# A change to a kernel

A Trainium2 kernel in raw Bass. Each change is traced through the code before it is run; then its result is given, and at the end why.

## The inputs

From the reference program:

~~~python
kernel_name = 'mk_cond_resid_d2_seqx_r4_254f24'
~~~

The reference program's inputs, by name, type and shape:

~~~text
x: float32 [32, 256, 256]
cond_1024: float32 [32, 256]
L0_cond_weight_matrix: float32 [512, 256]
L0_cond_W_proj: float32 [256, 256]
L0_cond_b_proj: float32 [256]
L1_cond_Wq1: float32 [256, 256]
L1_cond_bq1: float32 [256]
L1_cond_Wq2: float32 [256, 256]
L1_cond_bq2: float32 [256]
L1_cond_Wk1: float32 [256, 256]
L1_cond_bk1: float32 [256]
L1_cond_Wk2: float32 [256, 256]
L1_cond_bk2: float32 [256]
L1_cond_Wv: float32 [512, 256]
L1_cond_bv: float32 [256]
L1_cond_alpha: float32 []
~~~

## The kernel

This version passes the check below.

~~~python
from contextlib import ExitStack
import concourse.bass as bass
from concourse import mybir
ALU = mybir.AluOpType
ACT = mybir.ActivationFunctionType
AX = mybir.AxisListType
F32 = mybir.dt.float32
F32R = mybir.dt.float32r
P = 128
def build(nc, x_columns, we_rows, wu_rows, wp_rows, wq1_rows, wk1_rows, wq2_columns, wk2_columns, wv1_rows, wv2_rows,
          cond_columns, bias_columns, alpha, out):
    B, _, DT, S = x_columns.shape
    D = DT * P
    ST = S // P
    SCALE = float(D) ** -0.5
    assert DT == 2 and ST == 2 and B >= 8
    BROW = {n: i for i, n in enumerate(("bp", "bq1", "bk1", "bq2", "bk2", "bv"))}
    VN = D + 2
    NX, NO, NP, NV = 4, 3, 3, 3
    with ExitStack() as ctx:
        def sb(name, shape, dt=F32):
            return ctx.enter_context(nc.sbuf_tensor(name, shape, dt))
        def ps(name, shape):
            return ctx.enter_context(nc.psum_tensor(name, shape, F32))
        def sem(name):
            return ctx.enter_context(nc.semaphore(name))
        we_in = sb("we_in", [P, DT, D])
        wu_in = sb("wu_in", [P, DT, D])
        wp_in = sb("wp_in", [P, DT, D])
        wq1_in = sb("wq1_in", [P, DT, D])
        wk1_in = sb("wk1_in", [P, DT, D])
        wq2T_in = sb("wq2T_in", [P, DT, D])
        wk2T_in = sb("wk2T_in", [P, DT, D + 1])
        wv1_in = sb("wv1_in", [P, DT, D])
        wv2_in = sb("wv2_in", [P, DT, D])
        alpha_in = sb("alpha_in", [P, 1])
        condT = sb("condT", [P, DT, B])
        biasT = sb("biasT", [P, DT, len(BROW)])
        ident = sb("ident", [P, P])
        ones = sb("ones", [P, P])
        zeros = sb("zeros", [P, DT, S])
        warm = sb("warm", [P, 2])
        w_h = sb("w_h", [P, DT, D], F32R)
        w_l = sb("w_l", [P, DT, D], F32R)
        h_h = sb("h_h", [P, DT, D], F32R)
        h_l = sb("h_l", [P, DT, D], F32R)
        wv_h = sb("wv_h", [P, DT, VN], F32R)
        wv_l = sb("wv_l", [P, DT, VN], F32R)
        uT = sb("uT", [P, DT, B])
        rT = sb("rT", [P, DT, B])
        h0T = sb("h0T", [P, DT])
        q1T = sb("q1T", [P, DT, B])
        heads = sb("heads", [P, DT, B])
        bb = sb("bb", [P, DT, 1])
        cT = sb("cT", [P, DT, B])
        rowT = sb("rowT", [P, DT, B])
        c0_col = sb("c0_col", [P, 1])
        a1_neg = sb("a1_neg", [P, B])
        a1_diff = sb("a1_diff", [P, B])
        a1_exp = sb("a1_exp", [P, B])
        a1_sum = sb("a1_sum", [P, B])
        a1_rec = sb("a1_rec", [P, B])
        alpha_p1 = sb("alpha_p1", [P, B])
        neg_alpha_p1 = sb("neg_alpha_p1", [P, B])
        a_row_sum = sb("a_row_sum", [P, B])
        x_col = sb("x_col", [P, NX, DT, S])
        x_h = sb("x_h", [P, 2, DT, S], F32R)
        x_l = sb("x_l", [P, 2, DT, S], F32R)
        x1_h = sb("x1_h", [P, 2, DT, S], F32R)
        x1_l = sb("x1_l", [P, 2, DT, S], F32R)
        t_h = sb("t_h", [P, 2, DT, S], F32R)
        t_l = sb("t_l", [P, 2, DT, S], F32R)
        v_h = sb("v_h", [P, NV, ST, D], F32R)
        v_l = sb("v_l", [P, NV, ST, D], F32R)
        neg_max = sb("neg_max", [P, ST])
        neg_top = sb("neg_top", [P, ST])
        exp_bias = sb("exp_bias", [P, ST])
        e_nat = sb("e_nat", [P, ST, S])
        den = sb("den", [P, ST])
        r_den = sb("r_den", [P, ST])
        a_nat = sb("a_nat", [P, ST, S])
        a_h = sb("a_h", [P, 2, ST, S], F32R)
        a_l = sb("a_l", [P, 2, ST, S], F32R)
        o_sb = sb("o_sb", [P, NO, DT, S])
        o_ps = ps("o_ps", [P, NP, DT, S])
        t_ps = ps("t_ps", [P, DT, S])
        s_ps = ps("s_ps", [P, ST, S])
        at_ps = ps("at_ps", [P, ST, S])
        v_ps = ps("v_ps", [P, ST, 512])
        ld = {n: sem("ld_" + n) for n in ("we", "wu", "wp", "wq1", "wk1", "wq2", "wk2", "wv1", "wv2", "cond", "bias", "alpha")}
        x_loaded = [sem(f"x_loaded{n}") for n in range(NX)]
        o_stored = [sem(f"o_stored{n}") for n in range(NO)]
        ident_zero = sem("ident_zero")
        ident_made = sem("ident_made")
        ones_made = sem("ones_made")
        zeros_made = sem("zeros_made")
        pad_made = sem("pad_made")
        prep_pe = {n: sem("pe_" + n) for n in ("u", "r", "h", "h0", "heads", "sums")}
        prep_sb = {n: sem("sb_" + n) for n in ("w", "wh", "wl", "u", "r", "hh", "hl", "bb", "h0", "c0", "vh", "vl", "w2h", "w2l", "q1", "heads",
                                               "a1_neg", "sums", "a1_exp", "a1_sum", "a1_rec", "alpha_p1", "p1_columns", "a_row_sum",
                                               "c", "c_scaled", "rowT")}
        xh_done, xs_done = sem("xh_done"), sem("xs_done")
        x1_done, x1h_done, x1l_done = sem("x1_done"), sem("x1h_done"), sem("x1l_done")
        t_done, th_done, tl_done = sem("t_done"), sem("th_done"), sem("tl_done")
        v_done, vh_done, vl_done = sem("v_done"), sem("vh_done"), sem("vl_done")
        s_done, max_done, top_done, bias_done = sem("s_done"), sem("max_done"), sem("top_done"), sem("bias_done")
        e_done, rden_done, a_done = sem("e_done"), sem("rden_done"), sem("a_done")
        at_done, ah_done, al_done = sem("at_done"), sem("ah_done"), sem("al_done")
        av_done, o_done = sem("av_done"), sem("o_done")
        def pieces(bank):
            flat = bank.rearrange("p t n -> p (t n)")
            return [flat[:, n:n + DT * B].rearrange("p (t b) -> p t b", t=DT) for n in range(0, 512, DT * B)]
        u_ps = pieces(s_ps[:])[0]
        r_ps, q1_ps, k1_ps, c_ps = pieces(at_ps[:])[:4]
        sums_ps = at_ps[:].rearrange("p t n -> p (t n)")[:, 8 * B:9 * B]
        h0_ps = t_ps[:, :, 0:1]
        c0_ps = t_ps[:, 0, 1:2]
        def bias_of(name, t):
            return biasT[:, t, BROW[name]:BROW[name] + 1]
        block = ctx.enter_context(nc.Block())
        WARM_UP = 14
        @block.sync
        def _(sp):
            def load(j):
                if j >= NX:
                    sp.wait_ge(xs_done, j - NX + 1)
                sp.dma_start(x_col[:, j % NX], x_columns[j]).then_inc(x_loaded[j % NX], 16)
            load(0)
            sp.dma_start(we_in[:], we_rows).then_inc(ld["we"], 16)
            sp.dma_start(wk2T_in[:], wk2_columns).then_inc(ld["wk2"], 16)
            sp.dma_start(wq2T_in[:], wq2_columns).then_inc(ld["wq2"], 16)
            load(1)
            sp.dma_start(wv2_in[:], wv2_rows).then_inc(ld["wv2"], 16)
            sp.dma_start(wq1_in[:], wq1_rows).then_inc(ld["wq1"], 16)
            sp.dma_start(wk1_in[:], wk1_rows).then_inc(ld["wk1"], 16)
            load(2)
            sp.dma_start(wv1_in[:], wv1_rows).then_inc(ld["wv1"], 16)
            sp.dma_start(alpha_in[:], alpha.rearrange("(a n) -> a n", a=1).to_broadcast([P, 1])).then_inc(ld["alpha"], 16)
            load(3)
            for j in range(B):
                if j + NX < B:
                    load(j + NX)
                sp.wait_ge(o_done, j + 1)
                sp.dma_start(out[j], o_sb[:, j % NO]).then_inc(o_stored[j % NO], 16)
            for n in range(NO):
                sp.wait_ge(o_stored[n], 16 * len(range(n, B, NO)))
        @block.gpsimd
        def _(pool):
            nc.gpsimd.memset(ident[:], 0.0).then_inc(ident_zero, 1)
            pool.wait_ge(ident_zero, 1)
            nc.gpsimd.affine_select(out=ident[:], in_=ident[:], compare_op=ALU.not_equal, fill=1.0,
                                    base=0, pattern=[[-1, P]], channel_multiplier=1).then_inc(ident_made, 1)
            nc.gpsimd.memset(zeros[:], 0.0).then_inc(zeros_made, 1)
            nc.gpsimd.memset(ones[:], 1.0).then_inc(ones_made, 1)
            pool.wait_ge(zeros_made, 1)
            for j in range(B):
                pool.wait_ge(x_loaded[j % NX], 16 * (j // NX + 1))
                if j >= 2:
                    pool.wait_ge(x1_done, j - 1)
                nc.gpsimd.tensor_tensor(x_h[:, j % 2], x_col[:, j % NX], zeros[:], ALU.add).then_inc(xh_done, 1)
                pool.wait_ge(xh_done, j + 1)
                nc.gpsimd.tensor_tensor(x_l[:, j % 2], x_col[:, j % NX], x_h[:, j % 2].bitcast(F32), ALU.subtract).then_inc(xs_done, 1)
                if j == 0:
                    nc.gpsimd.memset(wv_h[:, :, D:VN].bitcast(F32), 0.0)
                    nc.gpsimd.memset(wv_l[:, :, D:VN].bitcast(F32), 0.0).then_inc(pad_made, 1)
        @block.tensor
        def _(pe):
            mm = nc.tensor.matmul
            def vector_product(dst, w, vT):
                for t in range(DT):
                    for c in range(DT):
                        last = mm(dst[:, t, :], w[:, c, t * P:(t + 1) * P], vT[:, c, :], start=(c == 0), stop=(c == DT - 1))
                return last
            def split_product(dst, terms, start=True):
                for n, (l, r) in enumerate(terms):
                    last = mm(dst, l, r, start=(start and n == 0), stop=(n == len(terms) - 1), skip_group_check=True)
                return last
            def rows_of_x1(i):
                n = i % 2
                for t in range(DT):
                    c0 = slice(t * P, (t + 1) * P)
                    last = split_product(o_ps[:, i % NP, t, :],
                                         [(w_h[:, c, c0], x_h[:, n, c, :]) for c in range(DT)]
                                         + [(w_l[:, c, c0], x_h[:, n, c, :]) for c in range(DT)]
                                         + [(w_h[:, c, c0], x_l[:, n, c, :]) for c in range(DT)], start=(t == 0))
                last.then_inc(x1_done, 1)
            def queries(i):
                n = i % 2
                for e in range(DT):
                    c0 = slice(e * P, (e + 1) * P)
                    last = split_product(t_ps[:, e, :],
                                         [(h_h[:, c, c0], x1_h[:, n, c, :]) for c in range(DT)]
                                         + [(h_l[:, c, c0], x1_h[:, n, c, :]) for c in range(DT)]
                                         + [(h_h[:, c, c0], x1_l[:, n, c, :]) for c in range(DT)])
                last.then_inc(t_done, 1)
            def values(i):
                n = i % 2
                for k in range(ST):
                    c0 = slice(k * P, (k + 1) * P)
                    last = split_product(v_ps[:, k, 0:VN],
                                         [(x1_h[:, n, c, c0], wv_h[:, c, :]) for c in range(DT)]
                                         + [(x1_h[:, n, c, c0], wv_l[:, c, :]) for c in range(DT)]
                                         + [(x1_l[:, n, c, c0], wv_h[:, c, :]) for c in range(DT)])
                last.then_inc(v_done, 1)
            def scores(i):
                n = i % 2
                pe.wait_ge(th_done, i + 1)
                for s in range(ST):
                    c0 = slice(s * P, (s + 1) * P)
                    split_product(s_ps[:, s, :],
                                  [(t_h[:, n, c, c0], x1_h[:, n, c, :]) for c in range(DT)]
                                  + [(t_h[:, n, c, c0], x1_l[:, n, c, :]) for c in range(DT)], start=(s == 0))
                pe.wait_ge(tl_done, i + 1)
                for s in range(ST):
                    c0 = slice(s * P, (s + 1) * P)
                    last = split_product(s_ps[:, s, :], [(t_l[:, n, c, c0], x1_h[:, n, c, :]) for c in range(DT)], start=False)
                last.then_inc(s_done, 1)
            def transposes(i):
                pe.wait_ge(al_done, i)
                pe.wait_ge(a_done, i + 1)
                for k in range(ST):
                    for s in range(ST):
                        last = nc.tensor.transpose(at_ps[:, k, s * P:(s + 1) * P], a_nat[:, s, k * P:(k + 1) * P], ident[:])
                last.then_inc(at_done, 1)
            def mix(i):
                n, m = i % 2, i % NV
                pe.wait_ge(vl_done, i + 1)
                pe.wait_ge(ah_done, i + 1)
                for t in range(DT):
                    c0 = slice(t * P, (t + 1) * P)
                    split_product(o_ps[:, i % NP, t, :],
                                  [(v_h[:, m, k, c0], a_h[:, n, k, :]) for k in range(ST)]
                                  + [(v_l[:, m, k, c0], a_h[:, n, k, :]) for k in range(ST)], start=False)
                pe.wait_ge(al_done, i + 1)
                for t in range(DT):
                    c0 = slice(t * P, (t + 1) * P)
                    last = split_product(o_ps[:, i % NP, t, :], [(v_h[:, m, k, c0], a_l[:, n, k, :]) for k in range(ST)], start=False)
                last.then_inc(av_done, 1)
            pe.wait_ge(ident_made, 1)
            for n in range(WARM_UP):
                nc.tensor.transpose(v_ps[:, 1, 0:P], ident[:], ident[:])
            pe.wait_ge(ld["cond"], 16)
            pe.wait_ge(ld["wp"], 16)
            vector_product(u_ps, wp_in, condT).then_inc(prep_pe["u"], 1)
            pe.wait_ge(prep_sb["u"], 1)
            pe.wait_ge(ld["wu"], 16)
            vector_product(r_ps, wu_in, uT).then_inc(prep_pe["r"], 1)
            pe.wait_ge(prep_sb["wh"], 1)
            pe.wait_ge(prep_sb["wl"], 1)
            pe.wait_ge(xs_done, 1)
            rows_of_x1(0)
            pe.wait_ge(ld["wq2"], 16)
            pe.wait_ge(ld["wk2"], 16)
            for t in range(DT):
                for c in range(DT):
                    last = mm(v_ps[:, t, 0:D + 1], wq2T_in[:, c, t * P:(t + 1) * P], wk2T_in[:, c, :], start=(c == 0), stop=(c == DT - 1))
                last.then_inc(prep_pe["h"], 1)
            pe.wait_ge(ld["bias"], 16)
            vector_product(h0_ps, wk2T_in, biasT[:, :, BROW["bq2"]:BROW["bq2"] + 1])
            pe.wait_ge(ones_made, 1)
            pe.wait_ge(prep_sb["bb"], 1)
            for c in range(DT):
                last = mm(c0_ps, ones[:], bb[:, c, :], start=(c == 0), stop=(c == DT - 1))
            last.then_inc(prep_pe["h0"], 1)
            pe.wait_ge(prep_sb["hh"], DT)
            pe.wait_ge(prep_sb["hl"], DT)
            pe.wait_ge(prep_sb["c0"], 1)
            pe.wait_ge(x1l_done, 1)
            queries(0)
            pe.wait_ge(xs_done, 2)
            rows_of_x1(1)
            pe.wait_ge(pad_made, 1)
            for n in ("vh", "vl", "w2h", "w2l"):
                pe.wait_ge(prep_sb[n], 1)
            values(0)
            scores(0)
            pe.wait_ge(prep_sb["r"], 1)
            pe.wait_ge(ld["wq1"], 16)
            vector_product(q1_ps, wq1_in, condT)
            pe.wait_ge(ld["wk1"], 16)
            vector_product(k1_ps, wk1_in, condT).then_inc(prep_pe["heads"], 1)
            pe.wait_ge(x1l_done, 2)
            queries(1)
            pe.wait_ge(prep_sb["heads"], 1)
            for c in range(DT):
                mm(sums_ps, ones[:], heads[:, c, :], start=(c == 0), stop=(c == DT - 1))
            pe.wait_ge(ld["wv1"], 16)
            vector_product(c_ps, wv1_in, condT).then_inc(prep_pe["sums"], 1)
            pe.wait_ge(xs_done, 3)
            rows_of_x1(2)
            pe.wait_ge(vl_done, 1)
            values(1)
            pe.wait_ge(prep_sb["c"], 1)
            transposes(0)
            for i in range(1, B - 2):
                scores(i)
                mix(i - 1)
                pe.wait_ge(x1l_done, i + 2)
                queries(i + 1)
                pe.wait_ge(xs_done, i + 3)
                pe.wait_ge(o_done, i)
                rows_of_x1(i + 2)
                pe.wait_ge(vl_done, i + 1)
                values(i + 1)
                transposes(i)
            scores(B - 2)
            pe.wait_ge(x1l_done, B)
            queries(B - 1)
            pe.wait_ge(vl_done, B - 1)
            values(B - 1)
            pe.wait_ge(e_done, B - 1)
            scores(B - 1)
            transposes(B - 2)
            mix(B - 3)
            mix(B - 2)
            transposes(B - 1)
            mix(B - 1)
        @block.scalar
        def _(act):
            copy, activation = nc.scalar.copy, nc.scalar.activation
            act.dma_start(wp_in[:], wp_rows).then_inc(ld["wp"], 16)
            act.dma_start(condT[:], cond_columns).then_inc(ld["cond"], 16)
            act.dma_start(biasT[:], bias_columns).then_inc(ld["bias"], 16)
            act.dma_start(wu_in[:], wu_rows).then_inc(ld["wu"], 16)
            act.wait_ge(ident_made, 1)
            activation(warm[:, 0:1], ident[:, 0:1], ACT.Gelu)
            act.wait_ge(prep_sb["w"], 1)
            copy(w_h[:], we_in[:]).then_inc(prep_sb["wh"], 1)
            act.wait_ge(prep_pe["u"], 1)
            act.wait_ge(ld["bias"], 16)
            for t in range(DT):
                last = activation(uT[:, t, :], u_ps[:, t, :], ACT.Gelu, bias=bias_of("bp", t))
            last.then_inc(prep_sb["u"], 1)
            activation(warm[:, 1:2], ident[:, 0:1], ACT.Exp)
            def x1_high(i):
                act.wait_ge(x1_done, i + 1)
                for t in range(DT):
                    last = activation(x1_h[:, i % 2, t, :], o_ps[:, i % NP, t, :], ACT.Identity, bias=rT[:, t, i:i + 1])
                last.then_inc(x1h_done, 1)
            def t_high(i):
                act.wait_ge(t_done, i + 1)
                for e in range(DT):
                    last = activation(t_h[:, i % 2, e, :], t_ps[:, e, :], ACT.Identity, bias=h0T[:, e:e + 1])
                last.then_inc(th_done, 1)
            def v_high(i):
                act.wait_ge(v_done, i + 1)
                copy(v_h[:, i % NV], v_ps[:, :, 0:D]).then_inc(vh_done, 1)
            def a_high(i):
                act.wait_ge(at_done, i + 1)
                copy(a_h[:, i % 2], at_ps[:]).then_inc(ah_done, 1)
            def exponent(i):
                act.wait_ge(bias_done, i + 1)
                for s in range(ST):
                    last = activation(e_nat[:, s, :], s_ps[:, s, :], ACT.Exp, bias=exp_bias[:, s:s + 1],
                                      accum_out=den[:, s:s + 1])
                last.then_inc(e_done, 1)
            def normalise(i):
                act.wait_ge(rden_done, i + 1)
                for s in range(ST):
                    last = activation(a_nat[:, s, :], e_nat[:, s, :], ACT.Identity, bias=neg_alpha_p1[:, i:i + 1],
                                      scale=r_den[:, s:s + 1])
                last.then_inc(a_done, 1)
            act.wait_ge(prep_sb["r"], 1)
            x1_high(0)
            for t in range(DT):
                act.wait_ge(prep_pe["h"], t + 1)
                activation(h_h[:, t, :], v_ps[:, t, 0:D], ACT.Copy, scale=SCALE).then_inc(prep_sb["hh"], 1)
            act.wait_ge(pad_made, 1)
            activation(wv_h[:, :, D:D + 1], v_ps[:, :, D:D + 1], ACT.Copy, scale=SCALE).then_inc(prep_sb["w2h"], 1)
            act.wait_ge(ld["wv2"], 16)
            copy(wv_h[:, :, 0:D], wv2_in[:]).then_inc(prep_sb["vh"], 1)
            act.wait_ge(prep_sb["h0"], 1)
            t_high(0)
            x1_high(1)
            v_high(0)
            exponent(0)
            t_high(1)
            act.wait_ge(prep_sb["sums"], 1)
            activation(a1_exp[:], a1_diff[:], ACT.Exp).then_inc(prep_sb["a1_exp"], 1)
            x1_high(2)
            act.wait_ge(prep_sb["p1_columns"], 1)
            normalise(0)
            for i in range(1, B - 1):
                a_high(i - 1)
                v_high(i)
                exponent(i)
                t_high(i + 1)
                normalise(i)
                if i + 2 < B:
                    x1_high(i + 2)
            v_high(B - 1)
            a_high(B - 2)
            exponent(B - 1)
            normalise(B - 1)
            a_high(B - 1)
        @block.vector
        def _(dve):
            tt, ts, stt = nc.vector.tensor_tensor, nc.vector.tensor_scalar, nc.vector.scalar_tensor_tensor
            def x1_low(i):
                dve.wait_ge(x1h_done, i + 1)
                for t in range(DT):
                    last = stt(out=x1_l[:, i % 2, t, :], in0=o_ps[:, i % NP, t, :], scalar=rT[:, t, i:i + 1],
                               in1=x1_h[:, i % 2, t, :].bitcast(F32), op0=ALU.add, op1=ALU.subtract)
                last.then_inc(x1l_done, 1)
            def t_low(i):
                dve.wait_ge(th_done, i + 1)
                for e in range(DT):
                    last = stt(out=t_l[:, i % 2, e, :], in0=t_ps[:, e, :], scalar=h0T[:, e:e + 1],
                               in1=t_h[:, i % 2, e, :].bitcast(F32), op0=ALU.add, op1=ALU.subtract)
                last.then_inc(tl_done, 1)
            def v_low(i):
                dve.wait_ge(vh_done, i + 1)
                tt(v_l[:, i % NV], v_ps[:, :, 0:D], v_h[:, i % NV].bitcast(F32), ALU.subtract).then_inc(vl_done, 1)
            def a_low(i):
                dve.wait_ge(ah_done, i + 1)
                tt(a_l[:, i % 2], at_ps[:], a_h[:, i % 2].bitcast(F32), ALU.subtract).then_inc(al_done, 1)
            def maximum(i):
                dve.wait_ge(s_done, i + 1)
                nc.vector.tensor_reduce(neg_max[:], s_ps[:], AX.X, ALU.max, negate=True).then_inc(max_done, 1)
            def exponent_bias(i):
                shift = v_ps[:, :, D:D + 1].rearrange("p s o -> p (s o)")
                dve.wait_ge(vh_done, i + 1)
                dve.wait_ge(max_done, i + 1)
                stt(out=neg_top[:], in0=neg_max[:], scalar=c0_col[:], in1=shift, op0=ALU.subtract, op1=ALU.subtract).then_inc(top_done, 1)
                dve.wait_ge(top_done, i + 1)
                stt(out=exp_bias[:], in0=neg_top[:], scalar=c0_col[:], in1=shift, op0=ALU.add, op1=ALU.add).then_inc(bias_done, 1)
            def denominator(i):
                dve.wait_ge(e_done, i + 1)
                nc.vector.reciprocal(r_den[:], den[:]).then_inc(rden_done, 1)
            def output(i):
                dve.wait_ge(av_done, i + 1)
                if i >= NO:
                    dve.wait_ge(o_stored[i % NO], 16 * (i // NO))
                tt(o_sb[:, i % NO], o_ps[:, i % NP], rowT[:, :, i:i + 1].to_broadcast([P, DT, S]), ALU.add).then_inc(o_done, 1)
            dve.wait_ge(ident_made, 1)
            dve.wait_ge(ld["we"], 16)
            for t in range(DT):
                block_t = we_in[:, t, t * P:(t + 1) * P]
                last = tt(block_t, block_t, ident[:], ALU.add)
            last.then_inc(prep_sb["w"], 1)
            dve.wait_ge(prep_sb["wh"], 1)
            tt(w_l[:], we_in[:], w_h[:].bitcast(F32), ALU.subtract).then_inc(prep_sb["wl"], 1)
            dve.wait_ge(ld["bias"], 16)
            tt(bb[:], biasT[:, :, BROW["bq2"]:BROW["bq2"] + 1], biasT[:, :, BROW["bk2"]:BROW["bk2"] + 1], ALU.mult).then_inc(prep_sb["bb"], 1)
            dve.wait_ge(prep_pe["r"], 1)
            nc.vector.tensor_copy(rT[:], r_ps).then_inc(prep_sb["r"], 1)
            x1_low(0)
            dve.wait_ge(prep_sb["hh"], DT)
            dve.wait_ge(prep_sb["w2h"], 1)
            for t in range(DT):
                stt(out=h_l[:, t, :], in0=v_ps[:, t, 0:D], scalar=SCALE, in1=h_h[:, t, :].bitcast(F32),
                    op0=ALU.mult, op1=ALU.subtract).then_inc(prep_sb["hl"], 1)
            stt(out=wv_l[:, :, D:D + 1], in0=v_ps[:, :, D:D + 1], scalar=SCALE, in1=wv_h[:, :, D:D + 1].bitcast(F32),
                op0=ALU.mult, op1=ALU.subtract).then_inc(prep_sb["w2l"], 1)
            dve.wait_ge(prep_pe["h0"], 1)
            ts(h0T[:].rearrange("p (t o) -> p t o", o=1), h0_ps, SCALE, None, ALU.mult).then_inc(prep_sb["h0"], 1)
            ts(c0_col[:], c0_ps, SCALE, None, ALU.mult).then_inc(prep_sb["c0"], 1)
            dve.wait_ge(prep_sb["vh"], 1)
            tt(wv_l[:, :, 0:D], wv2_in[:], wv_h[:, :, 0:D].bitcast(F32), ALU.subtract).then_inc(prep_sb["vl"], 1)
            t_low(0)
            x1_low(1)
            def heads_of_cond():
                dve.wait_ge(prep_pe["heads"], 1)
                for t in range(DT):
                    last = ts(q1T[:, t, :], q1_ps[:, t, :], bias_of("bq1", t), None, ALU.add)
                last.then_inc(prep_sb["q1"], 1)
                dve.wait_ge(prep_sb["q1"], 1)
                for t in range(DT):
                    last = stt(out=heads[:, t, :], in0=k1_ps[:, t, :], scalar=bias_of("bk1", t), in1=q1T[:, t, :],
                               op0=ALU.add, op1=ALU.mult)
                last.then_inc(prep_sb["heads"], 1)
            def uniform_softmax():
                dve.wait_ge(prep_pe["sums"], 1)
                ts(a1_neg[:], sums_ps, -SCALE, None, ALU.mult).then_inc(prep_sb["a1_neg"], 1)
                dve.wait_ge(prep_sb["a1_neg"], 1)
                stt(out=a1_diff[:], in0=sums_ps, scalar=SCALE, in1=a1_neg[:], op0=ALU.mult, op1=ALU.add)\
                    .then_inc(prep_sb["sums"], 1)
                for t in range(DT):
                    last = ts(cT[:, t, :], c_ps[:, t, :], bias_of("bv", t), None, ALU.add)
                last.then_inc(prep_sb["c"], 1)
            def p1_columns():
                dve.wait_ge(prep_sb["a1_exp"], 1)
                ts(a1_sum[:], a1_exp[:], float(S), None, ALU.mult).then_inc(prep_sb["a1_sum"], 1)
                dve.wait_ge(prep_sb["a1_sum"], 1)
                nc.vector.reciprocal(a1_rec[:], a1_sum[:]).then_inc(prep_sb["a1_rec"], 1)
                dve.wait_ge(prep_sb["a1_rec"], 1)
                dve.wait_ge(ld["alpha"], 16)
                stt(out=alpha_p1[:], in0=a1_exp[:], scalar=alpha_in[:], in1=a1_rec[:], op0=ALU.mult, op1=ALU.mult)\
                    .then_inc(prep_sb["alpha_p1"], 1)
                dve.wait_ge(prep_sb["alpha_p1"], 1)
                ts(neg_alpha_p1[:], alpha_p1[:], -1.0, None, ALU.mult).then_inc(prep_sb["p1_columns"], 1)
                ts(a_row_sum[:], alpha_p1[:], -float(S), 1.0, ALU.mult, ALU.add).then_inc(prep_sb["a_row_sum"], 1)
            def rows():
                dve.wait_ge(prep_sb["a_row_sum"], 1)
                dve.wait_ge(prep_sb["c"], 1)
                for t in range(DT):
                    last = tt(cT[:, t, :], cT[:, t, :], a_row_sum[:], ALU.mult)
                last.then_inc(prep_sb["c_scaled"], 1)
                dve.wait_ge(prep_sb["c_scaled"], 1)
                tt(rowT[:], cT[:], rT[:], ALU.add).then_inc(prep_sb["rowT"], 1)
            maximum(0)
            dve.wait_ge(prep_sb["c0"], 1)
            exponent_bias(0)
            v_low(0)
            heads_of_cond()
            denominator(0)
            uniform_softmax()
            t_low(1)
            p1_columns()
            x1_low(2)
            for i in range(1, B - 1):
                a_low(i - 1)
                maximum(i)
                exponent_bias(i)
                if i == 1:
                    rows()
                    dve.wait_ge(prep_sb["rowT"], 1)
                if i < B - 2:
                    output(i - 1)
                v_low(i)
                denominator(i)
                t_low(i + 1)
                if i + 2 < B:
                    x1_low(i + 2)
            v_low(B - 1)
            maximum(B - 1)
            exponent_bias(B - 1)
            a_low(B - 2)
            denominator(B - 1)
            output(B - 3)
            output(B - 2)
            a_low(B - 1)
            output(B - 1)
_BIASES = ["L0_cond_b_proj", "L1_cond_bq1", "L1_cond_bk1", "L1_cond_bq2", "L1_cond_bk2", "L1_cond_bv"]
def _rows(a):
    return a.reshape(a.shape[0] // P, P, a.shape[1]).transpose(1, 0, 2)
def _columns(a):
    return _rows(a.T)
def kernel(**inputs):
    import numpy as _np
    import concourse.bacc as _bacc
    from concourse import mybir as _mybir
    from concourse.bass_utils import run_bass_kernel_spmd as _run
    nc = _bacc.Bacc("TRN2", target_bir_lowering=False, num_devices=1)
    arrays, args = {}, []
    given = {name: _np.asarray(a) for name, a in inputs.items()}
    x = given["x"]
    b, s, d = x.shape
    wul, wv = given["L0_cond_weight_matrix"], given["L1_cond_Wv"]
    laid_out = {
        "x_columns": x.reshape(b, s, d // P, P).transpose(0, 3, 2, 1),
        "we_rows": _rows(wul[d:]),
        "wu_rows": _rows(wul[:d]),
        "wp_rows": _rows(given["L0_cond_W_proj"]),
        "wq1_rows": _rows(given["L1_cond_Wq1"]),
        "wk1_rows": _rows(given["L1_cond_Wk1"]),
        "wq2_columns": _columns(given["L1_cond_Wq2"]),
        "wk2_columns": _columns(_np.concatenate([given["L1_cond_Wk2"], given["L1_cond_bk2"][None, :]], axis=0)),
        "wv1_rows": _rows(wv[:d]),
        "wv2_rows": _rows(wv[d:]),
        "cond_columns": _columns(given["cond_1024"]),
        "bias_columns": _columns(_np.stack([given[name] for name in _BIASES])),
        "alpha": given["L1_cond_alpha"],
    }
    for name, a in laid_out.items():
        a = _np.ascontiguousarray(a)
        arrays[f"in_{name}"] = a
        args.append(nc.dram_tensor(f"in_{name}", a.shape, _mybir.dt.from_np(a.dtype), kind="ExternalInput").ap())
    out = nc.dram_tensor("out_0", (b, P, d // P, s), _mybir.dt.float32, kind="ExternalOutput").ap()
    build(nc, *args, out)
    r = _run(nc, [arrays], core_ids=[0])
    return r.results[0]["out_0"].transpose(0, 3, 2, 1).reshape(b, s, d)
~~~

## The check

Each version is built for the chip and then run in the instruction-level simulator with its race detector on. The run must end, and the outputs must be finite and agree with the reference within bounds. A version can fail by a data race, a semaphore race, a deadlock, NaN or inf, wrong values, a read of memory that it has not written, or a refusal by the build. The simulator fills memory that was never written with NaN and refuses most reads of bytes that still belong to an earlier tile.

## Change 1, to the kernel above

~~~diff
--- before.py
+++ after.py
@@ -50,8 +50,7 @@
         rT = sb("rT", [P, DT, B])
         h0T = sb("h0T", [P, DT])
         q1T = sb("q1T", [P, DT, B])
-        heads = sb("heads", [P, DT, B])
-        bb = sb("bb", [P, DT, 1])
+        heads = sb("heads", [P, DT, B + 1])
         cT = sb("cT", [P, DT, B])
         rowT = sb("rowT", [P, DT, B])
         c0_col = sb("c0_col", [P, 1])
@@ -96,7 +95,7 @@
         zeros_made = sem("zeros_made")
         pad_made = sem("pad_made")
         prep_pe = {n: sem("pe_" + n) for n in ("u", "r", "h", "h0", "heads", "sums")}
-        prep_sb = {n: sem("sb_" + n) for n in ("w", "wh", "wl", "u", "r", "hh", "hl", "bb", "h0", "c0", "vh", "vl", "w2h", "w2l", "q1", "heads",
+        prep_sb = {n: sem("sb_" + n) for n in ("w", "wh", "wl", "u", "r", "hh", "hl", "h0", "c0", "vh", "vl", "w2h", "w2l", "q1", "heads",
                                                "a1_neg", "sums", "a1_exp", "a1_sum", "a1_rec", "alpha_p1", "p1_columns", "a_row_sum",
                                                "c", "c_scaled", "rowT")}
         xh_done, xs_done = sem("xh_done"), sem("xs_done")
@@ -106,25 +105,28 @@
         s_done, max_done, top_done, bias_done = sem("s_done"), sem("max_done"), sem("top_done"), sem("bias_done")
         e_done, rden_done, a_done = sem("e_done"), sem("rden_done"), sem("a_done")
         at_done, ah_done, al_done = sem("at_done"), sem("ah_done"), sem("al_done")
+        a2_done, ah2_done = sem("a2_done"), sem("ah2_done")
         av_done, o_done = sem("av_done"), sem("o_done")
         def pieces(bank):
             flat = bank.rearrange("p t n -> p (t n)")
             return [flat[:, n:n + DT * B].rearrange("p (t b) -> p t b", t=DT) for n in range(0, 512, DT * B)]
         u_ps = pieces(s_ps[:])[0]
         r_ps, q1_ps, k1_ps, c_ps = pieces(at_ps[:])[:4]
-        sums_ps = at_ps[:].rearrange("p t n -> p (t n)")[:, 8 * B:9 * B]
-        h0_ps = t_ps[:, :, 0:1]
-        c0_ps = t_ps[:, 0, 1:2]
+        sums_ps = at_ps[:].rearrange("p t n -> p (t n)")[:, 8 * B:9 * B + 1]
+        h0_ps = pieces(s_ps[:])[1][:, :, 0:1]
+        last_ps = (at_ps[:, 0, :], t_ps[:, 0, :])
         def bias_of(name, t):
             return biasT[:, t, BROW[name]:BROW[name] + 1]
         block = ctx.enter_context(nc.Block())
-        WARM_UP = 14
+        WARM_UP = 7
         @block.sync
         def _(sp):
             def load(j):
                 if j >= NX:
                     sp.wait_ge(xs_done, j - NX + 1)
                 sp.dma_start(x_col[:, j % NX], x_columns[j]).then_inc(x_loaded[j % NX], 16)
+            sp.dma_start(wp_in[:], wp_rows).then_inc(ld["wp"], 16)
+            sp.dma_start(wu_in[:], wu_rows).then_inc(ld["wu"], 16)
             load(0)
             sp.dma_start(we_in[:], we_rows).then_inc(ld["we"], 16)
             sp.dma_start(wk2T_in[:], wk2_columns).then_inc(ld["wk2"], 16)
@@ -133,17 +135,21 @@
             sp.dma_start(wv2_in[:], wv2_rows).then_inc(ld["wv2"], 16)
             sp.dma_start(wq1_in[:], wq1_rows).then_inc(ld["wq1"], 16)
             sp.dma_start(wk1_in[:], wk1_rows).then_inc(ld["wk1"], 16)
+            sp.dma_start(wv1_in[:], wv1_rows).then_inc(ld["wv1"], 16)
             load(2)
-            sp.dma_start(wv1_in[:], wv1_rows).then_inc(ld["wv1"], 16)
             sp.dma_start(alpha_in[:], alpha.rearrange("(a n) -> a n", a=1).to_broadcast([P, 1])).then_inc(ld["alpha"], 16)
             load(3)
-            for j in range(B):
+            for j in range(B - 1):
                 if j + NX < B:
                     load(j + NX)
                 sp.wait_ge(o_done, j + 1)
                 sp.dma_start(out[j], o_sb[:, j % NO]).then_inc(o_stored[j % NO], 16)
+            for t in range(DT):
+                sp.wait_ge(o_done, B + t)
+                sp.dma_start(out[B - 1][:, t, :], o_sb[:, (B - 1) % NO, t, :]).then_inc(o_stored[(B - 1) % NO], 16)
             for n in range(NO):
-                sp.wait_ge(o_stored[n], 16 * len(range(n, B, NO)))
+                last = DT - 1 if n == (B - 1) % NO else 0
+                sp.wait_ge(o_stored[n], 16 * (len(range(n, B, NO)) + last))
         @block.gpsimd
         def _(pool):
             nc.gpsimd.memset(ident[:], 0.0).then_inc(ident_zero, 1)
@@ -179,19 +185,27 @@
                 n = i % 2
                 for t in range(DT):
                     c0 = slice(t * P, (t + 1) * P)
-                    last = split_product(o_ps[:, i % NP, t, :],
-                                         [(w_h[:, c, c0], x_h[:, n, c, :]) for c in range(DT)]
-                                         + [(w_l[:, c, c0], x_h[:, n, c, :]) for c in range(DT)]
-                                         + [(w_h[:, c, c0], x_l[:, n, c, :]) for c in range(DT)], start=(t == 0))
+                    split_product(o_ps[:, i % NP, t, :],
+                                  [(w_h[:, c, c0], x_h[:, n, c, :]) for c in range(DT)]
+                                  + [(w_h[:, c, c0], x_l[:, n, c, :]) for c in range(DT)], start=(t == 0))
+                if i == 0:
+                    pe.wait_ge(prep_sb["wl"], 1)
+                for t in range(DT):
+                    c0 = slice(t * P, (t + 1) * P)
+                    last = split_product(o_ps[:, i % NP, t, :], [(w_l[:, c, c0], x_h[:, n, c, :]) for c in range(DT)], start=False)
                 last.then_inc(x1_done, 1)
             def queries(i):
                 n = i % 2
                 for e in range(DT):
                     c0 = slice(e * P, (e + 1) * P)
-                    last = split_product(t_ps[:, e, :],
-                                         [(h_h[:, c, c0], x1_h[:, n, c, :]) for c in range(DT)]
-                                         + [(h_l[:, c, c0], x1_h[:, n, c, :]) for c in range(DT)]
-                                         + [(h_h[:, c, c0], x1_l[:, n, c, :]) for c in range(DT)])
+                    split_product(t_ps[:, e, :],
+                                  [(h_h[:, c, c0], x1_h[:, n, c, :]) for c in range(DT)]
+                                  + [(h_h[:, c, c0], x1_l[:, n, c, :]) for c in range(DT)], start=(e == 0))
+                if i == 0:
+                    pe.wait_ge(prep_sb["hl"], DT)
+                for e in range(DT):
+                    c0 = slice(e * P, (e + 1) * P)
+                    last = split_product(t_ps[:, e, :], [(h_l[:, c, c0], x1_h[:, n, c, :]) for c in range(DT)], start=False)
                 last.then_inc(t_done, 1)
             def values(i):
                 n = i % 2
@@ -222,10 +236,21 @@
                     for s in range(ST):
                         last = nc.tensor.transpose(at_ps[:, k, s * P:(s + 1) * P], a_nat[:, s, k * P:(k + 1) * P], ident[:])
                 last.then_inc(at_done, 1)
+            def last_transposes(i):
+                for s in range(ST):
+                    pe.wait_ge((a_done, a2_done)[s], (i + 1, 1)[s])
+                    for k in range(ST):
+                        last = nc.tensor.transpose(last_ps[k][:, s * P:(s + 1) * P], a_nat[:, s, k * P:(k + 1) * P], ident[:])
+                last.then_inc(at_done, 1)
+            def keep_warm(n):
+                for _ in range(n):
+                    nc.tensor.transpose(v_ps[:, 1, 0:P], ident[:], ident[:])
             def mix(i):
                 n, m = i % 2, i % NV
                 pe.wait_ge(vl_done, i + 1)
                 pe.wait_ge(ah_done, i + 1)
+                if i == B - 1:
+                    pe.wait_ge(ah2_done, 1)
                 for t in range(DT):
                     c0 = slice(t * P, (t + 1) * P)
                     split_product(o_ps[:, i % NP, t, :],
@@ -237,16 +262,16 @@
                     last = split_product(o_ps[:, i % NP, t, :], [(v_h[:, m, k, c0], a_l[:, n, k, :]) for k in range(ST)], start=False)
                 last.then_inc(av_done, 1)
             pe.wait_ge(ident_made, 1)
-            for n in range(WARM_UP):
-                nc.tensor.transpose(v_ps[:, 1, 0:P], ident[:], ident[:])
+            keep_warm(WARM_UP)
             pe.wait_ge(ld["cond"], 16)
             pe.wait_ge(ld["wp"], 16)
             vector_product(u_ps, wp_in, condT).then_inc(prep_pe["u"], 1)
+            keep_warm(3)
             pe.wait_ge(prep_sb["u"], 1)
             pe.wait_ge(ld["wu"], 16)
             vector_product(r_ps, wu_in, uT).then_inc(prep_pe["r"], 1)
+            keep_warm(5)
             pe.wait_ge(prep_sb["wh"], 1)
-            pe.wait_ge(prep_sb["wl"], 1)
             pe.wait_ge(xs_done, 1)
             rows_of_x1(0)
             pe.wait_ge(ld["wq2"], 16)
@@ -256,41 +281,36 @@
                     last = mm(v_ps[:, t, 0:D + 1], wq2T_in[:, c, t * P:(t + 1) * P], wk2T_in[:, c, :], start=(c == 0), stop=(c == DT - 1))
                 last.then_inc(prep_pe["h"], 1)
             pe.wait_ge(ld["bias"], 16)
-            vector_product(h0_ps, wk2T_in, biasT[:, :, BROW["bq2"]:BROW["bq2"] + 1])
-            pe.wait_ge(ones_made, 1)
-            pe.wait_ge(prep_sb["bb"], 1)
-            for c in range(DT):
-                last = mm(c0_ps, ones[:], bb[:, c, :], start=(c == 0), stop=(c == DT - 1))
-            last.then_inc(prep_pe["h0"], 1)
+            vector_product(h0_ps, wk2T_in, biasT[:, :, BROW["bq2"]:BROW["bq2"] + 1]).then_inc(prep_pe["h0"], 1)
             pe.wait_ge(prep_sb["hh"], DT)
-            pe.wait_ge(prep_sb["hl"], DT)
-            pe.wait_ge(prep_sb["c0"], 1)
             pe.wait_ge(x1l_done, 1)
             queries(0)
             pe.wait_ge(xs_done, 2)
             rows_of_x1(1)
+            pe.wait_ge(prep_sb["r"], 1)
+            pe.wait_ge(ld["wq1"], 16)
+            vector_product(q1_ps, wq1_in, condT)
+            pe.wait_ge(ld["wk1"], 16)
+            vector_product(k1_ps, wk1_in, condT)
+            pe.wait_ge(ld["wv1"], 16)
+            vector_product(c_ps, wv1_in, condT).then_inc(prep_pe["heads"], 1)
             pe.wait_ge(pad_made, 1)
             for n in ("vh", "vl", "w2h", "w2l"):
                 pe.wait_ge(prep_sb[n], 1)
             values(0)
+            pe.wait_ge(ones_made, 1)
+            pe.wait_ge(prep_sb["heads"], 1)
+            pe.wait_ge(prep_sb["c"], 1)
+            for c in range(DT):
+                last = mm(sums_ps, ones[:], heads[:, c, :], start=(c == 0), stop=(c == DT - 1))
+            last.then_inc(prep_pe["sums"], 1)
             scores(0)
-            pe.wait_ge(prep_sb["r"], 1)
-            pe.wait_ge(ld["wq1"], 16)
-            vector_product(q1_ps, wq1_in, condT)
-            pe.wait_ge(ld["wk1"], 16)
-            vector_product(k1_ps, wk1_in, condT).then_inc(prep_pe["heads"], 1)
             pe.wait_ge(x1l_done, 2)
             queries(1)
-            pe.wait_ge(prep_sb["heads"], 1)
-            for c in range(DT):
-                mm(sums_ps, ones[:], heads[:, c, :], start=(c == 0), stop=(c == DT - 1))
-            pe.wait_ge(ld["wv1"], 16)
-            vector_product(c_ps, wv1_in, condT).then_inc(prep_pe["sums"], 1)
             pe.wait_ge(xs_done, 3)
             rows_of_x1(2)
             pe.wait_ge(vl_done, 1)
             values(1)
-            pe.wait_ge(prep_sb["c"], 1)
             transposes(0)
             for i in range(1, B - 2):
                 scores(i)
@@ -313,25 +333,23 @@
             transposes(B - 2)
             mix(B - 3)
             mix(B - 2)
-            transposes(B - 1)
+            last_transposes(B - 1)
             mix(B - 1)
         @block.scalar
         def _(act):
             copy, activation = nc.scalar.copy, nc.scalar.activation
-            act.dma_start(wp_in[:], wp_rows).then_inc(ld["wp"], 16)
             act.dma_start(condT[:], cond_columns).then_inc(ld["cond"], 16)
             act.dma_start(biasT[:], bias_columns).then_inc(ld["bias"], 16)
-            act.dma_start(wu_in[:], wu_rows).then_inc(ld["wu"], 16)
             act.wait_ge(ident_made, 1)
             activation(warm[:, 0:1], ident[:, 0:1], ACT.Gelu)
-            act.wait_ge(prep_sb["w"], 1)
-            copy(w_h[:], we_in[:]).then_inc(prep_sb["wh"], 1)
             act.wait_ge(prep_pe["u"], 1)
             act.wait_ge(ld["bias"], 16)
             for t in range(DT):
                 last = activation(uT[:, t, :], u_ps[:, t, :], ACT.Gelu, bias=bias_of("bp", t))
             last.then_inc(prep_sb["u"], 1)
             activation(warm[:, 1:2], ident[:, 0:1], ACT.Exp)
+            act.wait_ge(prep_sb["w"], 1)
+            copy(w_h[:], we_in[:]).then_inc(prep_sb["wh"], 1)
             def x1_high(i):
                 act.wait_ge(x1_done, i + 1)
                 for t in range(DT):
@@ -373,13 +391,13 @@
             t_high(0)
             x1_high(1)
             v_high(0)
+            act.wait_ge(prep_sb["sums"], 1)
+            activation(a1_exp[:], a1_diff[:], ACT.Exp).then_inc(prep_sb["a1_exp"], 1)
             exponent(0)
             t_high(1)
-            act.wait_ge(prep_sb["sums"], 1)
-            activation(a1_exp[:], a1_diff[:], ACT.Exp).then_inc(prep_sb["a1_exp"], 1)
-            x1_high(2)
             act.wait_ge(prep_sb["p1_columns"], 1)
             normalise(0)
+            x1_high(2)
             for i in range(1, B - 1):
                 a_high(i - 1)
                 v_high(i)
@@ -391,8 +409,11 @@
             v_high(B - 1)
             a_high(B - 2)
             exponent(B - 1)
-            normalise(B - 1)
-            a_high(B - 1)
+            act.wait_ge(rden_done, B)
+            activation(a_nat[:, 0, :], e_nat[:, 0, :], ACT.Identity, bias=neg_alpha_p1[:, B - 1:B],
+                       scale=r_den[:, 0:1]).then_inc(a_done, 1)
+            act.wait_ge(at_done, B)
+            copy(a_h[:, (B - 1) % 2, 0, :], last_ps[0]).then_inc(ah_done, 1)
         @block.vector
         def _(dve):
             tt, ts, stt = nc.vector.tensor_tensor, nc.vector.tensor_scalar, nc.vector.scalar_tensor_tensor
@@ -441,7 +462,7 @@
             dve.wait_ge(prep_sb["wh"], 1)
             tt(w_l[:], we_in[:], w_h[:].bitcast(F32), ALU.subtract).then_inc(prep_sb["wl"], 1)
             dve.wait_ge(ld["bias"], 16)
-            tt(bb[:], biasT[:, :, BROW["bq2"]:BROW["bq2"] + 1], biasT[:, :, BROW["bk2"]:BROW["bk2"] + 1], ALU.mult).then_inc(prep_sb["bb"], 1)
+            tt(heads[:, :, B:B + 1], biasT[:, :, BROW["bq2"]:BROW["bq2"] + 1], biasT[:, :, BROW["bk2"]:BROW["bk2"] + 1], ALU.mult)
             dve.wait_ge(prep_pe["r"], 1)
             nc.vector.tensor_copy(rT[:], r_ps).then_inc(prep_sb["r"], 1)
             x1_low(0)
@@ -454,7 +475,6 @@
                 op0=ALU.mult, op1=ALU.subtract).then_inc(prep_sb["w2l"], 1)
             dve.wait_ge(prep_pe["h0"], 1)
             ts(h0T[:].rearrange("p (t o) -> p t o", o=1), h0_ps, SCALE, None, ALU.mult).then_inc(prep_sb["h0"], 1)
-            ts(c0_col[:], c0_ps, SCALE, None, ALU.mult).then_inc(prep_sb["c0"], 1)
             dve.wait_ge(prep_sb["vh"], 1)
             tt(wv_l[:, :, 0:D], wv2_in[:], wv_h[:, :, 0:D].bitcast(F32), ALU.subtract).then_inc(prep_sb["vl"], 1)
             t_low(0)
@@ -466,18 +486,19 @@
                 last.then_inc(prep_sb["q1"], 1)
                 dve.wait_ge(prep_sb["q1"], 1)
                 for t in range(DT):
-                    last = stt(out=heads[:, t, :], in0=k1_ps[:, t, :], scalar=bias_of("bk1", t), in1=q1T[:, t, :],
+                    last = stt(out=heads[:, t, 0:B], in0=k1_ps[:, t, :], scalar=bias_of("bk1", t), in1=q1T[:, t, :],
                                op0=ALU.add, op1=ALU.mult)
                 last.then_inc(prep_sb["heads"], 1)
+                for t in range(DT):
+                    last = ts(cT[:, t, :], c_ps[:, t, :], bias_of("bv", t), None, ALU.add)
+                last.then_inc(prep_sb["c"], 1)
             def uniform_softmax():
                 dve.wait_ge(prep_pe["sums"], 1)
-                ts(a1_neg[:], sums_ps, -SCALE, None, ALU.mult).then_inc(prep_sb["a1_neg"], 1)
+                ts(c0_col[:], sums_ps[:, B:B + 1], SCALE, None, ALU.mult).then_inc(prep_sb["c0"], 1)
+                ts(a1_neg[:], sums_ps[:, 0:B], -SCALE, None, ALU.mult).then_inc(prep_sb["a1_neg"], 1)
                 dve.wait_ge(prep_sb["a1_neg"], 1)
-                stt(out=a1_diff[:], in0=sums_ps, scalar=SCALE, in1=a1_neg[:], op0=ALU.mult, op1=ALU.add)\
+                stt(out=a1_diff[:], in0=sums_ps[:, 0:B], scalar=SCALE, in1=a1_neg[:], op0=ALU.mult, op1=ALU.add)\
                     .then_inc(prep_sb["sums"], 1)
-                for t in range(DT):
-                    last = ts(cT[:, t, :], c_ps[:, t, :], bias_of("bv", t), None, ALU.add)
-                last.then_inc(prep_sb["c"], 1)
             def p1_columns():
                 dve.wait_ge(prep_sb["a1_exp"], 1)
                 ts(a1_sum[:], a1_exp[:], float(S), None, ALU.mult).then_inc(prep_sb["a1_sum"], 1)
@@ -498,18 +519,20 @@
                 last.then_inc(prep_sb["c_scaled"], 1)
                 dve.wait_ge(prep_sb["c_scaled"], 1)
                 tt(rowT[:], cT[:], rT[:], ALU.add).then_inc(prep_sb["rowT"], 1)
+            heads_of_cond()
+            uniform_softmax()
             maximum(0)
             dve.wait_ge(prep_sb["c0"], 1)
             exponent_bias(0)
+            p1_columns()
             v_low(0)
-            heads_of_cond()
             denominator(0)
-            uniform_softmax()
             t_low(1)
-            p1_columns()
             x1_low(2)
             for i in range(1, B - 1):
                 a_low(i - 1)
+                if i == B - 2:
+                    v_low(i)
                 maximum(i)
                 exponent_bias(i)
                 if i == 1:
@@ -517,7 +540,7 @@
                     dve.wait_ge(prep_sb["rowT"], 1)
                 if i < B - 2:
                     output(i - 1)
-                v_low(i)
+                    v_low(i)
                 denominator(i)
                 t_low(i + 1)
                 if i + 2 < B:
@@ -527,10 +550,21 @@
             exponent_bias(B - 1)
             a_low(B - 2)
             denominator(B - 1)
+            dve.wait_ge(rden_done, B)
+            ts(a_nat[:, 1, :], e_nat[:, 1, :], r_den[:, 1:2], neg_alpha_p1[:, B - 1:B], ALU.mult, ALU.add).then_inc(a2_done, 1)
             output(B - 3)
             output(B - 2)
-            a_low(B - 1)
-            output(B - 1)
+            dve.wait_ge(at_done, B)
+            nc.vector.tensor_copy(a_h[:, (B - 1) % 2, 1, :], last_ps[1]).then_inc(ah2_done, 1)
+            dve.wait_ge(ah2_done, 1)
+            dve.wait_ge(ah_done, B)
+            for k in range(ST):
+                last = tt(a_l[:, (B - 1) % 2, k, :], last_ps[k], a_h[:, (B - 1) % 2, k, :].bitcast(F32), ALU.subtract)
+            last.then_inc(al_done, 1)
+            dve.wait_ge(av_done, B)
+            dve.wait_ge(o_stored[(B - 1) % NO], 16 * ((B - 1) // NO))
+            for t in range(DT):
+                ts(o_sb[:, (B - 1) % NO, t, :], o_ps[:, (B - 1) % NP, t, :], rowT[:, t, B - 1:B], None, ALU.add).then_inc(o_done, 1)
 _BIASES = ["L0_cond_b_proj", "L1_cond_bq1", "L1_cond_bk1", "L1_cond_bq2", "L1_cond_bk2", "L1_cond_bv"]
 def _rows(a):
     return a.reshape(a.shape[0] // P, P, a.shape[1]).transpose(1, 0, 2)
~~~

### Trace

**Step 1. The hunks in order.**
- `heads` grows to [P, DT, B+1]; `bb` and semaphore `bb` go. New semaphores `a2_done`, `ah2_done`.
- `sums_ps` is columns 8B to 9B+1 of the at_ps bank; `h0_ps` moves to s_ps piece 1; `c0_ps` goes; `last_ps` = at_ps[:,0], t_ps[:,0]. WARM_UP is 7.
- SP: wp and wu loads arrive, wv1 moves up, the last output is stored in two halves.
- PE: `rows_of_x1` and `queries` put the low-weight terms last; new `last_transposes`, `keep_warm`, `ah2_done` wait; start-up reordered; hl and c0 waits moved or dropped.
- ACT: `wh` comes after Gelu; a1_exp before exponent(0); x1_high(2) after normalise(0); last normalise and a_high halved.
- DVE: bias product into heads column B; c0 in `uniform_softmax`; cT in `heads_of_cond`; start reordered; at i = B-2 `v_low(i)` precedes `maximum(i)`; the tail is split.

**Step 2. Removed bb.** PE reads `heads[:, c, :]`, B+1 columns. Who writes column B? The DVE tt with no increment. It precedes, on the same queue, the stt that raises `heads`; the PE waits `prep_sb["heads"]`. The skill page on PSUM calls VectorE's queue strict FIFO, and only the later increment is waited on. Columns 0:B come from the stt. All bytes are written.

**Step 3. Start-up cycle?** ACT waits `pe_u`, makes uT, then waits `w` and makes wh. PE runs u, waits `u`, runs r, waits `wh`. DVE makes w, waits wh, makes wl, waits `pe_r`. PE's r needs only uT and wu, so no cycle. rows_of_x1(0) waits wl before its w_l terms. queries(0) waits hl = 2 before its h_l terms; DVE's hl needs hh, w2h and pad_made, none of them later on PE.

**Step 4. Accumulation bits.** o_ps slots and t_ps are 2·256·4 = 2048 bytes, one bank each. With `start=(e == 0)` the first matmul clears the bank's bits, the e = 1 half finds them clear and overwrites, and the low terms with start=False add. Correct under the zero-region rule of the Trainium skill's PSUM page. The small at_ps products each start and finish in sequence, so clearing old bits harms nothing.

**Step 5. h0 in s_ps.** u_ps was read by ACT before `sb_u`, on which PE waited. scores(0) overwrites h0_ps; it waits th_done 1, and t_high(0) follows ACT's wait on `h0`, raised by DVE's read. Closed by `act.wait_ge(prep_sb["h0"], 1)`.

**Step 6. at_ps sharing.** q1, k1, c follow `sb_r`, so r_ps has been read. sums waits `heads` and `c`, both raised after DVE's reads. transposes(0) waits a_done 1, and normalise(0) waits `p1_columns`, which on DVE comes after c0, a1_neg and a1_diff read sums_ps. Ordered.

**Step 7. First trip for deadlock.** DVE: heads, c, sums, maximum(0) (s_done 1), exponent_bias(0) (vh_done 1), p1_columns (a1_exp), v_low(0), denominator(0). ACT: v_high(0), a1_exp after sums, exponent(0), t_high(1), normalise(0), x1_high(2). PE: values(0), sums, scores(0), queries(1), rows(2), then waits vl 1. PE's t_done 2 and x1_done 3 precede that wait. Every wait has an earlier source.

**Step 8. keep_warm.** It writes v_ps bank 1 only before the h products on PE; no other engine reads it by then.

**Step 9. The moved v_low.** v_ps columns D of both banks are `shift`, read by both stt of `exponent_bias(i)`. What holds back `values(i+1)`, which writes `v_ps[:, k, 0:VN]`, VN = D+2, column D included? Only `pe.wait_ge(vl_done, i + 1)`.
- Middle trip i = 3 (B > 5): DVE runs exponent_bias(3), output(2), v_low(3), so vl_done = 4 implies both shift reads. Ordered.
- Trip i = B-2: DVE runs a_low(B-3), v_low(B-2) raising vl_done to B-1, then maximum(B-2) and exponent_bias(B-2). With B = 8: v_low(6) gives vl_done 7, then exponent_bias(6).

PE after the loop: `scores(B - 2)`, wait x1l_done B, `queries(B - 1)`, `pe.wait_ge(vl_done, B - 1)`, `values(B - 1)`. Could another wait carry the order?
- scores(B-2) waits th_done and tl_done B-1, from DVE's t_low(B-2) in trip B-3.
- x1l_done = B comes from x1_low(B-1), also trip B-3 (i+2 = B-1).
- queries(B-1) waits for nothing else.
- e_done B-1 would imply bias_done B-1, but that wait stands after `values(B - 1)`.

Thus values(B-1) may start once v_low(B-2) is done, while exponent_bias(B-2) is still before its shift reads. Its maximum waits for s_done B-1, which scores(B-2) raises just before queries. The PE write and the DVE reads of v_ps column D have no order. The bank is shared as well, so a PSUM collision is possible.

**Step 10. Does the ACT side rescue it?** ACT's v_high(B-2) precedes v_low(B-2); exponent(B-2) reads no v_ps. No edge runs from exponent_bias(B-2) to PE before values(B-1). The race stands.

**Step 11. Tail.** DVE's write of a_nat[:,1] follows a_low(B-2), whose ah_done B-1 implies at_done B-1, so transposes(B-2) have read it. e_done B covers e_nat. last_transposes reuses at_ps after al_done B-1 in mix(B-2), and t_ps after tl_done B in scores(B-1). a_h's slot was read by mix(B-3), before at_done B. ACT reads at_ps, then ah_done B admits DVE. mix(B-1) waits ah_done, ah2_done, al_done. The ts takes SBUF fp32 pointer scalars, legal. o_done reaches B+1 for the two half stores, and the slot's final count adds 16.

**Step 12. Weighing.** Start-up and tail close. The one fault is in step 9: before the change `v_low` came last and stood for the shift reads; now at i = B-2 it does not. The missing order holds whatever the timing, and a race detector should report it before any value is compared. The forecast is a data race on v_ps between values(B-1) and exponent_bias(B-2).

Verdict before the run: it fails with a data race (chance of passing: 4 in 100).

### Result

The version failed with a data race.

~~~text
PsumBankConflict: PSUM bank conflict (core 0): DVE READ(v_ps) and the earlier PE WRITE(v_ps) both use PSUM bank 6, partitions 0-31, and nothing orders them: the earlier instruction is PE instruction #2031 and engine DVE is only synchronized with PE instructions through #2013.
Prior Instruction I-2750 :  PE Matmult out=[dt.float32@v_ps_set:[[1024, 128], [1, 258]]] in=[dt.float32r@wv_h_set+258:[[516, 128], [1, 258]], dt.float32r@x1_l_set+768:[[1024, 128], [1, 128]]] start_tensor_calc=False stop_tensor_calc=True tile_size=(128, 128) tile_position=(0, 0) 
Current Instruction I-4088 : DVE TensorScalarPtr wait:S[max_done]>=31 out=[dt.float32@neg_top_set:[[2, 128], [1, 2]]] in=[dt.float32@neg_max_set:[[2, 128], [1, 2]], dt.float32@c0_col_set:[[1, 128], [1, 1]], dt.float32@v_ps_set+256:[[1024, 128], [512, 2]]] op0=AluOpType.subtract reverse0=False op1=AluOpType.subtract reverse1=False apply_transpose=False is_tensor_scalar_addr=False is_scalar_tensor_tensor=True is_tensor_tensor_scan=False negate_second_output=False  update:S[top_done]++1
~~~

## Trying a fix

Step 9 found it. `max_done` >= 31 makes the DVE read `exponent_bias(30)`, so B = 32; PE #2031 is in `values(31)`, eighteen matmuls past #2013, the end of `scores(30)`. PE needs `bias_done` 31 before those writes; waiting there keeps the early `v_low`.

~~~diff
--- before.py
+++ after.py
@@ -328,4 +328,5 @@
             queries(B - 1)
             pe.wait_ge(vl_done, B - 1)
+            pe.wait_ge(bias_done, B - 1)
             values(B - 1)
             pe.wait_ge(e_done, B - 1)
~~~

The second shift read raises `bias_done` after waiting for the first, so count B - 1 covers both. No cycle arises: `exponent_bias(B - 2)` needs only `scores(B - 2)` and `v_high(B - 2)`, whose sources precede the new wait. The increment to B follows `scores(B - 1)`, hence the wait. The remaining risk is a fault in the split tail that the stopped run had not reached; its waits and final store count of 192 agree. Chance of passing: 90 in 100.

The patched version passed the check.

The pass confirms, in the simulator, that the new wait closes the race; the patched version was not run on a chip. It cures the fault. It gives up overlap of `values(B - 1)` with `maximum(B - 2)` and `exponent_bias(B - 2)`; moving the `e_done` wait up would order more. The forecast's "needs only" is false: the DVE queue also puts `a_low(B - 3)` first, whose source precedes the wait too.

## Why change 1 failed

The deciding rule is in the message and on the Trainium skill's PSUM page: two engines on one bank and quadrant must be ordered. Before the change, DVE issued `v_low(i)` after `exponent_bias(i)` in every trip, so `vl_done` also covered the shift reads. By that page an overlap on a chip raises `PSUM_COLLISION` and the reader mostly gets wrong data; whether this timing overlaps there was not run.

The trace in hindsight. The forecast was right. Step 9 decided it, and step 10 rightly found no rescue through ACT. Two details in step 9 are false. First, it has `scores(B - 2)` wait "th_done and tl_done B-1, from DVE's t_low(B-2)"; `th_done` is raised by ACT's `t_high(B-2)`, only `tl_done` by DVE. The conclusion stands, as both lie in trip B-3. Second, it says that "Only" the wait on `vl_done` holds back `values(i+1)`. In trips 1 to B-3, `pe.wait_ge(o_done, i)` holds it back too, since DVE issues `output(i - 1)` after `exponent_bias(i)`. No such wait stands before `values(B - 1)`, so the fault remains. The pass of the patched version settles, for the simulator, the doubts closed in steps 2 to 8 and 11, since those lines are unchanged there.

To carry over. When a read of a PSUM bank is moved to after the operation whose semaphore the next writer waits on, check that the writer is still ordered, by its waits or through other engines, after every earlier read of that bank and quadrant, peeled last iterations included.
